# A change to a kernel

A Trainium2 kernel in raw Bass. Each change is traced through the code before it is run; then its result is given, and at the end why.

## The inputs

From the reference program:

~~~python
kernel_name = 'mk_hybrid_d1_jaxref_r8_61ff16'
~~~

The reference program's inputs, by name, type and shape:

~~~text
L0_attn_a_x: float32 [8, 512, 128]
L0_attn_a_Wq: float32 [128, 128]
L0_attn_a_Wk: float32 [128, 128]
L0_attn_a_Wv: float32 [128, 128]
L0_attn_a_Wbeta: float32 [16, 128]
L0_attn_a_bbeta: float32 [16]
L0_attn_a_Wmix: float32 [16, 128]
L0_attn_a_bmix: float32 [16]
L0_attn_a_Wgate: float32 [8, 128]
L0_attn_a_bgate: float32 [8]
L0_attn_a_Wout: float32 [128, 128]
L0_attn_a_bout: float32 [128]
L0_attn_a_ln_g: float32 [128]
L0_attn_a_ln_b: float32 [128]
L0_attn_b_qkv_w: float32 [384, 128]
L0_attn_b_qkv_b: float32 [384]
L0_attn_b_proj_w: float32 [128, 128]
L0_attn_b_proj_b: float32 [128]
L0_ffn_weight: float32 [128, 128]
~~~

## The kernel

This version passes the check below. Parts that the changes do not touch are left out, as marked.

~~~python
import math
from contextlib import ExitStack
import numpy as np
import concourse.bass as bass
from concourse import mybir
F32 = mybir.dt.float32
BF16 = mybir.dt.bfloat16
ALU = mybir.AluOpType
ACT = mybir.ActivationFunctionType
AX = mybir.AxisListType
B, T, D = 8, 512, 128
P = 128
C = T // P
H, J, DH = 8, 2, 16
HJ = H * J
QUAD = 32
HA, DA = 16, 8
LN_EPS = 1e-5
DEN_EPS = 1e-6
BETA_CAP = math.log(0.9999)
SCALE = 1.0 / math.sqrt(DA)
NEG = -3.0e38
W_Q, W_K, W_V = 0, 128, 256
W_GATES = 384
N_GATES = 2 * HJ + H
W_OUT = W_GATES + N_GATES
W_FFN = W_OUT + D
W_QKV = W_FFN + D
W_PROJ = W_QKV + 3 * D
N_W = W_PROJ + D
N_TOK = 2 * D + N_GATES
V_GATES, V_BOUT, V_LNG, V_LNB, V_QKV = 0, 40, 168, 296, 424
V_PROJ = V_QKV + 3 * D
N_V = V_PROJ + D
C_ID, C_TRI, C_AFTER = 0, 128, 256
C_HEAD = 384
C_SLOPE = C_HEAD + H
C_COS = C_SLOPE + HJ
C_SIN = C_COS + C * DA // 2
N_C = C_SIN + C * DA // 2
PRODUCTS = [(0, 0), (0, 1), (1, 0), (1, 1), (0, 2), (2, 0)]
K_MAX = 96
K_ALL = K_MAX + 3
MAX_GROUPS = [(qt, h, n) for qt, n in enumerate((4, 2, 1, 1)) for h in range(0, HA, n)]
NG = len(MAX_GROUPS)
EXP_GROUPS = [(kt, c0, n) for kt, n in enumerate((1, 1, 2, 4)) for c0 in range(0, 4, n)]
NE = len(EXP_GROUPS)
P_OFF = [0, 512, 896, 1152]
P_LEN = 1280
SCAN_STEPS = 91
MID_STEPS = 45
ATTN_STEPS = 21
SCAN_PHASES = 29
AT_VALUES = 84
def at_scan(phase):
    return 97.0 * phase / SCAN_PHASES
def at_chunk(c, s):
    return at_scan(9 + 4 * (c + 1) + s)
def at_mid(n):
    return 1 + 5.0 * n
def at_max(n):
    return 36.0 * n / NG
def at_minus(n):
    return 36 + n
def at_exp(n):
    return 41 + 40.0 * n / (4 * NE)
def at_tail(n):
    return 82 + 1.9 * n
def interleave(*rows):
    due = [[next(r), i, r] for i, r in enumerate(rows)]
    while due:
        first = min(due, key=lambda d: d[:2])
        place = next(first[2], None)
        if place is None:
            due.remove(first)
        else:
            assert place >= first[0], (place, first[0])
            first[0] = place
def hybrid_block(nc, x, weights, vectors, consts, consts_bf, scratch, out):
    with ExitStack() as ctx:
        def sb(name, shape, dt=F32):
            return ctx.enter_context(nc.sbuf_tensor(name, shape, dt))
        def sem(name):
            return ctx.enter_context(nc.semaphore(name))
        ps = ctx.enter_context(nc.psum_tensor("ps", [P, 8, 512], F32))
# ... lines 86 to 91 left out
        half = sb("half", [P, C])
        x0 = sb("x0", [P, C, D])
        xb = sb("xb", [P, C, D])
        xnb = sb("xnb", [P, C, D])
        x1 = sb("x1", [P, C, D])
        x2 = sb("x2", [P, C, D])
        xk = sb("xk", [P, C, D])
        class Norm:
            def __init__(self, side):
                self.xn = sb(side + "_xn", [P, C, D])
                self.xnt = sb(side + "_xnt", [P, T])
                self.stats = sb(side + "_stats", [P, C, 6])
                self.mv = sb(side + "_mv", [P, 5, C])
                self.mean = sb(side + "_mean", [P, C])
                self.ve = sb(side + "_ve", [P, C])
                self.rstd = sb(side + "_rstd", [P, C])
        sn, mn, an = Norm("scan"), Norm("mid"), Norm("attn")
        qT = sb("qT", [P, T])
        kT = sb("kT", [P, T])
# ... lines 111 to 153 left out
        mT = sb("mT", [P, T], BF16)
# ... lines 155 to 166 left out
        xn_scan = sem("xn_scan")
# ... lines 168 to 196 left out
        y_ready = sem("y_ready")
        xb_ready = sem("xb_ready")
        mid_step = sem("mid_step")
        var_mid = sem("var_mid")
# ... lines 201 to 204 left out
        out_ps = sem("out_ps")
        x1_ready = sem("x1_ready")
        ffn_ps = sem("ffn_ps")
        x2_ready = sem("x2_ready")
        qkv_ps = sem("qkv_ps")
        qkv_ready = sem("qkv_ready")
        rope_pool = sem("rope_pool")
        rope_ready = sem("rope_ready")
        qkt_ps = sem("qkt_ps")
        part0 = sem("part0")
        res1 = sem("res1")
        part1 = sem("part1")
        part2 = sem("part2")
        va_ready = sem("va_ready")
        spilled = sem("spilled")
        attn_step = sem("attn_step")
        xk_ready = sem("xk_ready")
        stacked = sem("stacked")
        max_ps = sem("max_ps")
        max_done = sem("max_done")
        mparts_ready = sem("mparts_ready")
        mt_ps = sem("mt_ps")
        mt_ready = sem("mt_ready")
        mstacked = sem("mstacked")
        sc_ps = sem("sc_ps")
        probs_ready = sem("probs_ready")
        pv_ps = sem("pv_ps")
        ot_ready = sem("ot_ready")
        ctx_ps = sem("ctx_ps")
        ctx_ready = sem("ctx_ready")
        ct_ps = sem("ct_ps")
        ct_ready = sem("ct_ready")
        proj_ps = sem("proj_ps")
        var_attn = sem("var_attn")
# ... lines 239 to 244 left out
        stored = sem("stored")
        out_free = sem("out_free")
        ident = cst[:, C_ID:C_ID + P]
        tri = cst[:, C_TRI:C_TRI + P]
        after = cst[:, C_AFTER:C_AFTER + P]
# ... lines 250 to 254 left out
        PS_MID, PS_A, PS_B, PS_PV = 4, 5, 6, 7
        def tiles(ap):
            return ap.rearrange("o (c p) d -> p (o c) d", p=P)
        def row_vector(col):
            return vec[:, col:col + D].unsqueeze(1).broadcast_to([P, C, D])
        def token_bank(n):
            return ps[:, n, :].rearrange("p (c d) -> p c d", d=D)
        def rotation():
            xa = qkv[:, :, 0:2 * D].rearrange("p c (h e) -> p c h e", e=DA)
            cs = [cst[:, n:n + C * DA // 2].rearrange("p (c e) -> p c e", c=C).unsqueeze(2)
                  .broadcast_to([P, C, 2 * HA, DA // 2]) for n in (C_COS, C_SIN)]
            return xa[:, :, :, 0:DA // 2], xa[:, :, :, DA // 2:], cs[0], cs[1]
        def decays_of(c):
            return dec[:, c % 2, :, :].rearrange("p (h j) t -> p h j t", j=J)
        def decayed_scores(eng, c, h0):
            return eng.tensor_tensor(am[:, h0:h0 + 4, :, :], decays_of(c)[:, h0:h0 + 4],
                                     gm[:, h0:h0 + 4, :].unsqueeze(2).broadcast_to([P, 4, J, P]), ALU.mult)
        def run(scan, mid, attn, eng):
            interleave(scan(0, True))
            interleave(scan(1, False), mid(0, True))
            with eng.Fori(0, B - 2) as b:
                interleave(scan(b + 2, False), mid(b + 1, False), attn(b))
            interleave(mid(B - 1, False), attn(B - 2))
            interleave(attn(B - 1))
        block = ctx.enter_context(nc.Block())
        @block.sync
        def _(sp):
            sp.dma_start(x0[:, :, :], tiles(x[0:1])).then_inc(x_in, 16)
            sp.dma_start(cst[:, :], consts).then_inc(loaded, 16)
            sp.dma_start(w[:, :], weights).then_inc(loaded, 16)
            sp.dma_start(vec[:, :], vectors.partition_broadcast(P)).then_inc(loaded, 16)
            sp.dma_start(cbf[:, :], consts_bf).then_inc(loaded, 16)
            sp.sem_inc(out_free, 1)
            def next_x(f):
                sp.wait_ge(xb_ready, f * 2 + 2)
                sp.dma_start(x0[:, :, :], tiles(x[bass.ds(f + 1, 1)])).then_inc(x_in, 16)
            def spill(m):
                for part, ready in enumerate((part0, part1, part2)):
                    sp.wait_ge(ready, m * 2 + 2)
                    sp.dma_start(scratch[part], parts[:, part, :]).then_inc(spilled, 16)
            def stack(m, first=False):
                sp.wait_ge(spilled, m * 48 + 48)
                if not first:
                    sp.wait_ge(sc_ps, m * 4 * NE)
                for n, (pq, pk) in enumerate(PRODUCTS):
                    for side, (dst, part) in enumerate(((qs, pq), (ks, pk))):
                        src = scratch[part, :, side * T:(side + 1) * T].rearrange("(h d) t -> d h t", d=DA)
                        sp.dma_start(dst[n * DA:(n + 1) * DA, :, :], src).then_inc(stacked, 16)
            def stack_maxima(b):
                sp.wait_ge(mt_ready, b + 1)
                for part in range(3):
                    sp.dma_start(qs[K_MAX + part:K_MAX + part + 1, :, :],
                                 mT[part * HA:(part + 1) * HA, :]).then_inc(mstacked, 16)
            def store(b):
                sp.wait_ge(out_ready, b + 2)
                sp.dma_start(tiles(out[bass.ds(b, 1)]), xk[:, :, :]).then_inc(stored, 16)
                sp.wait_ge(stored, b * 16 + 16)
                sp.sem_inc(out_free, 1)
            next_x(0)
            spill(0)
            stack(0, True)
            next_x(1)
            with sp.Fori(0, B - 3) as b:
                stack_maxima(b)
                spill(b + 1)
                next_x(b + 2)
                stack(b + 1)
                store(b)
            for b in (B - 3, B - 2):
                stack_maxima(b)
                spill(b + 1)
                stack(b + 1)
                store(b)
            stack_maxima(B - 1)
            store(B - 1)
        @block.gpsimd
        def _(pool):
            pool.memset(half[:, :], -0.5).then_inc(setup, 1)
            pool.memset(vg[:, :, :, :], 0.0).then_inc(setup, 1)
            pool.memset(va[:, :, :, :], 0.0).then_inc(setup, 1)
            pool.memset(state[:, :, :, :, :], 0.0).then_inc(setup, 1)
            pool.memset(qs[:, :, :], 0.0).then_inc(setup, 1)
            pool.memset(ks[:, :, :], 0.0).then_inc(setup, 1)
# ... lines 338 to 344 left out
            def rsqrt(ready, value, nb, done):
                pool.wait_ge(ready, value)
                pool.tensor_tensor(nb.rstd[:, :], nb.ve[:, :], half[:, :], ALU.pow).then_inc(done, 1)
            def scan(f, first):
                def triangles(c, h):
                    if c >= 1:
                        pool.wait_ge(e_ps, f * 16 + 4 * (c - 1) + 2 * (h + 1))
                    pool.tensor_tensor(
                        ae[:, H * h:H * h + H, :],
                        alog[:, c, H * h:H * h + H].unsqueeze(2).broadcast_to([P, H, P]),
                        tri.unsqueeze(1).broadcast_to([P, H, P]), ALU.mult).then_inc(ae_ready, 1)
                yield at_scan(0)
                rsqrt(var_scan, f + 1, sn, rstd_scan)
                yield at_scan(7)
                pool.wait_ge(log_ready, f + 1)
                triangles(0, 0)
                triangles(0, 1)
                for c in range(-1, C):
                    if c >= 0:
                        yield at_chunk(c, 0)
                        pool.wait_ge(gm_ready, f * 8 + 2 * c + 2)
                        pool.wait_ge(dec_ready, f * 16 + 4 * c + 4)
                        decayed_scores(pool, c, 4).then_inc(am_pool, 1)
                    if c + 2 < C:
                        yield at_chunk(c, 1)
                        triangles(c + 2, 0)
                        yield at_chunk(c, 2)
                        triangles(c + 2, 1)
                yield at_chunk(C - 1, 3)
                pool.wait_ge(xn_scan, f + 1)
                if not first:
                    pool.wait_ge(x1_ready, f)
                pool.tensor_tensor(xb[:, :, :], x0[:, :, :], row_vector(V_LNB), ALU.add).then_inc(xb_ready, 1)
                pool.tensor_tensor(xnb[:, :, :], sn.xn[:, :, :], row_vector(V_BOUT), ALU.add).then_inc(xb_ready, 1)
            def mid(m, first):
                yield at_mid(1)
                rsqrt(var_mid, m * 3 + 1, mn, rstd_mid)
                yield at_mid(3)
                rsqrt(var_mid, m * 3 + 2, mn, rstd_mid)
                yield at_mid(5)
                rsqrt(var_mid, m * 3 + 3, mn, rstd_mid)
                yield at_mid(9)
                pool.wait_ge(qkv_ready, m * 4 + 4)
                lo, hi, cos, sin = rotation()
                pool.tensor_tensor(ro[:, 0], hi, sin, ALU.mult).then_inc(rope_pool, 1)
                pool.tensor_tensor(ro[:, 1], lo, sin, ALU.mult).then_inc(rope_pool, 1)
            def attn(b):
                yield at_max(0)
                pool.wait_ge(x2_ready, b + 1)
                pool.wait_ge(out_free, b + 1)
                pool.tensor_tensor(xk[:, :, :], x2[:, :, :], row_vector(V_PROJ), ALU.add).then_inc(xk_ready, 1)
                yield at_tail(4)
                rsqrt(var_attn, b + 1, an, rstd_attn)
            run(scan, mid, attn, pool)
        @block.scalar
        def _(act):
            act.wait_ge(loaded, 64)
            def scan(f, first):
                def decays(c, n):
                    act.wait_ge(e_ps, f * 16 + 4 * c + n + 1)
                    act.activation(dec[:, c % 2, 4 * n:4 * n + 4, :], ps[:, n % 2, :], ACT.Exp).then_inc(dec_ready, 1)
                yield at_scan(2)
                act.wait_ge(xnt_ps, f + 1)
                act.activation(sn.xnt[:, :], ps[:, 0, :], ACT.Copy).then_inc(xnt_scan, 1)
                yield at_scan(4)
                act.wait_ge(kv_ps, f + 1)
                act.activation(ek, ps[:, 2:4, :].rearrange("p a (c n) -> p (a c) n", n=2 * D)[:, :, 0:D],
                               ACT.Exp).then_inc(elu_exp, 1)
                yield at_scan(5)
                act.wait_ge(gates_in, f + 1)
                act.activation(gex[:, :, 0:2 * HJ], gin[:, :, :], ACT.Exp).then_inc(gates_abs, 1)
                act.activation(gex[:, :, 2 * HJ:], gates[:, :, 2 * HJ:], ACT.Exp, scale=-1.0).then_inc(gates_exp, 1)
                act.wait_ge(gates_abs, f + 1)
                act.activation(bln[:, :, :], gex[:, :, 0:HJ], ACT.Ln, bias=1.0).then_inc(gates_exp, 1)
                yield at_scan(6)
                for n in range(2):
                    act.wait_ge(qk_ps, f * 2 + n + 1)
                    act.activation(eq[:, n, :], ps[:, n, :], ACT.Exp).then_inc(elu_exp, 1)
                for c in range(-1, C):
                    if c + 1 < C:
                        yield at_chunk(c, 0)
                        decays(c + 1, 0)
                        decays(c + 1, 1)
                    yield at_chunk(c, 1)
                    if c >= 0:
                        act.wait_ge(y_ps, f * C + c + 1)
                        act.activation(yT[:, :, :, :], ps[:, 3, :], ACT.Copy).then_inc(y_sb, 1)
                    if c + 1 < C:
                        act.wait_ge(pre_ps, f * C + c + 2)
                        act.activation(pdec[:, :, :], ps[:, 2, 0:J * P], ACT.Exp).then_inc(pdec_ready, 1)
                        decays(c + 1, 2)
                        decays(c + 1, 3)
            def mid(m, first):
                def turn_out(k, dst):
                    act.wait_ge(turned, m * 3 + k)
                    act.activation(dst, ps[:, PS_MID, :], ACT.Copy).then_inc(turned_sb, 1)
                def first_part(side):
                    act.wait_ge(qkt_ps, m * 2 + side + 1)
                    act.activation(parts[:, 0, side * T:side * T + T], ps[:, PS_MID, :], ACT.Copy).then_inc(part0, 1)
                def second_part(side):
                    act.wait_ge(res1, m * 2 + side + 1)
                    act.activation(parts[:, 1, side * T:side * T + T], resid[:, side, :], ACT.Copy).then_inc(part1, 1)
                yield at_mid(0)
                turn_out(1, ynt)
                yield at_mid(4)
                turn_out(2, mn.xnt[:, :])
                yield at_mid(6)
                turn_out(3, mn.xnt[:, :])
                yield at_mid(11)
                first_part(0)
                yield at_mid(12)
                first_part(1)
                second_part(0)
                yield at_mid(13)
                second_part(1)
            def attn(b):
                yield at_minus(2)
                act.wait_ge(mt_ps, b + 1)
                act.activation(mT[:, :], ps[:, PS_A, :].bitcast(BF16)[:, 0:T], ACT.Copy).then_inc(mt_ready, 1)
                for g in range(4):
                    for k, (kt, c0, m) in enumerate(EXP_GROUPS):
                        n = g * NE + k
                        yield at_exp(n)
                        width = T - kt * P
                        if g >= 1:
                            act.wait_ge(pv_ps, b * 16 + 4 * (g - 1) + kt + 1)
                        act.wait_ge(sc_ps, b * 4 * NE + n + 1)
                        act.activation(pT[:, c0:c0 + m, P_OFF[kt]:P_OFF[kt] + width],
                                       ps[:, PS_A + n % 2, 0:m * width].rearrange("p (m n) -> p m n", n=width),
                                       ACT.Exp, scale=SCALE).then_inc(probs_ready, 1)
                        if g >= 1 and k == 2:
                            act.wait_ge(pv_ps, b * 16 + 4 * g)
                            act.activation(oT[:, g - 1, :], ps[:, PS_PV, :], ACT.Copy).then_inc(ot_ready, 1)
                yield at_tail(0)
                act.wait_ge(pv_ps, b * 16 + 16)
                act.activation(oT[:, 3, :], ps[:, PS_PV, :], ACT.Copy).then_inc(ot_ready, 1)
                yield at_tail(2)
                act.wait_ge(ct_ps, b + 1)
                act.activation(cT, ps[:, PS_PV, :], ACT.Copy).then_inc(ct_ready, 1)
                yield at_tail(6)
                act.wait_ge(xnt_ps_attn, b + 1)
                act.activation(an.xnt[:, :], ps[:, PS_B, :], ACT.Copy).then_inc(xnt_attn, 1)
            run(scan, mid, attn, act)
        @block.tensor
        def _(pe):
            pe.wait_ge(loaded, 64)
            pe.wait_ge(setup, 9)
            pe.wait_ge(sign_ready, 1)
            def turn(dst, src):
                for c in range(C):
                    mm = pe.transpose(ps[:, dst, c * P:(c + 1) * P], src[:, c, :], ident)
                return mm
            def project(src, col, dst, width=D):
                for c in range(C):
                    mm = pe.matmul(ps[:, dst, c * width:(c + 1) * width], src[:, c * P:(c + 1) * P], col,
                                   start=True, stop=True)
                return mm
            def scan(f, first):
                def exponents(c, n):
                    if n % 2 == 0:
                        pe.wait_ge(ae_ready, f * 8 + 2 * c + n // 2 + 1)
                        if c == 0 and n == 0:
                            pe.wait_ge(qk_ready, f + 1)
                    m = 4 * c + n
                    if m >= 2:
                        pe.wait_ge(dec_ready, f * 16 + m - 1)
                    pe.matmul(ps[:, m % 2, :], after, ae[:, 4 * n:4 * n + 4, :],
                              start=True, stop=True).then_inc(e_ps, 1)
                def products(c, g):
                    if g == 0:
                        pe.wait_ge(pdec_ready, f * C + c + 1)
                        pe.wait_ge(km_ready, f * C + c + 1)
                    else:
                        pe.wait_ge(gm_ready, f * 8 + 2 * c + 1)
                    for i in range(4):
                        mm = pe.matmul(ps[:, 2, i * P:(i + 1) * P], kM[:, 4 * g + i, :],
                                       qT[:, c * P:(c + 1) * P], start=True, stop=True)
                    mm.then_inc(g_ps, 1)
                yield at_scan(2)
                pe.wait_ge(xn_scan, f + 1)
                turn(0, sn.xn).then_inc(xnt_ps, 1)
                yield at_scan(3)
                pe.wait_ge(xnt_scan, f + 1)
                project(sn.xnt, w[:, W_GATES:W_GATES + N_GATES], 1, N_GATES).then_inc(gates_ps, 1)
                for c in range(C):
                    mm = pe.matmul(ps[:, 2 + c // 2, (c % 2) * 2 * D:(c % 2 + 1) * 2 * D],
                                   sn.xnt[:, c * P:(c + 1) * P], w[:, W_K:W_K + 2 * D], start=True, stop=True)
                mm.then_inc(kv_ps, 1)
                yield at_scan(5)
                pe.matmul(ps[:, 0, :], w[:, W_Q:W_Q + D], sn.xnt[:, :], start=True, stop=True).then_inc(qk_ps, 1)
                pe.wait_ge(gates_in, f + 1)
                pe.matmul(ps[:, 1, :], w[:, W_K:W_K + D], sn.xnt[:, :], start=True, stop=True).then_inc(qk_ps, 1)
                for c in range(-1, C):
                    yield at_chunk(c, 0)
# ... lines 539 to 567 left out
                    if c + 1 < C:
# ... lines 569 to 577 left out
                        exponents(c + 1, 3)
                    yield at_chunk(c, 2)
                    if c >= 0:
                        pe.wait_ge(y_sb, f * C + c + 1)
# ... lines 582 to 586 left out
                    if c + 1 < C:
                        products(c + 1, 0)
                        yield at_chunk(c, 3)
                        products(c + 1, 1)
            def mid(m, first):
                yield at_mid(0)
                pe.wait_ge(y_ready, m * C + C)
                turn(PS_MID, ytok).then_inc(turned, 1)
                yield at_mid(1)
                pe.wait_ge(turned_sb, m * 3 + 1)
                project(ynt, w[:, W_OUT:W_OUT + D], PS_MID).then_inc(out_ps, 1)
                yield at_mid(4)
                pe.wait_ge(xn_mid, m * 2 + 1)
                turn(PS_MID, mn.xn).then_inc(turned, 1)
                yield at_mid(5)
                pe.wait_ge(turned_sb, m * 3 + 2)
                project(mn.xnt, sgn[:, :], PS_MID).then_inc(ffn_ps, 1)
                yield at_mid(6)
                pe.wait_ge(xn_mid, m * 2 + 2)
                turn(PS_MID, mn.xn).then_inc(turned, 1)
                for c in range(C):
                    yield at_mid(7 + 0.5 * c)
                    if c == 0:
                        pe.wait_ge(turned_sb, m * 3 + 3)
                    else:
                        pe.wait_ge(qkv_ready, m * 4 + c)
                    pe.matmul(ps[:, PS_MID, 0:3 * D], mn.xnt[:, c * P:(c + 1) * P], w[:, W_QKV:W_QKV + 3 * D],
                              start=True, stop=True).then_inc(qkv_ps, 1)
                for side in range(2):
                    yield at_mid(11 + side)
                    if side == 0:
                        pe.wait_ge(rope_ready, m + 1)
                    else:
                        pe.wait_ge(res1, m * 2 + 1)
                    for c in range(C):
                        mm = pe.transpose(ps[:, PS_MID, c * P:(c + 1) * P], qr[:, c, side * D:(side + 1) * D], ident)
                    mm.then_inc(qkt_ps, 1)
            def attn(b):
                for n, (qt, h0, m) in enumerate(MAX_GROUPS):
                    yield at_max(n)
                    if n == 0:
                        pe.wait_ge(out_ready, b + 1)
                        pe.wait_ge(stacked, (b + 1) * (16 * 2 * len(PRODUCTS)))
                    if n >= 3:
                        pe.wait_ge(max_done, b * NG + n - 2)
                    width = (qt + 1) * P
                    for i in range(m):
                        o = ps[:, PS_A + n % 3, i * width:(i + 1) * width]
                        pe.matmul(o, qs[0:K_MAX, h0 + i, qt * P:(qt + 1) * P], ks[0:K_MAX, h0 + i, 0:width],
                                  start=True, stop=False, skip_group_check=True)
                        mm = pe.matmul(o[:, qt * P:(qt + 1) * P], ident_bf, future_qk,
                                       start=False, stop=True, skip_group_check=True)
                    mm.then_inc(max_ps, 1)
                yield at_minus(1)
                pe.wait_ge(mparts_ready, b + 1)
                for c in range(C):
                    mm = pe.transpose(ps[:, PS_A, :].bitcast(BF16)[:, c * P:(c + 1) * P],
                                      mparts[:, c, :], ident_bf)
                mm.then_inc(mt_ps, 1)
                def scores(n):
                    g, (kt, c0, m) = n // NE, EXP_GROUPS[n % NE]
                    if n >= 2:
                        pe.wait_ge(probs_ready, b * 4 * NE + n - 1)
                    width = T - kt * P
                    for i in range(m):
                        h = 4 * g + c0 + i
                        o = ps[:, PS_A + n % 2, i * width:(i + 1) * width]
                        pe.matmul(o, ks[0:K_ALL, h, kt * P:(kt + 1) * P], qs[0:K_ALL, h, kt * P:T],
                                  start=True, stop=False, skip_group_check=True)
                        mm = pe.matmul(o[:, 0:P], ident_bf, future_kq, start=False, stop=True, skip_group_check=True)
                    mm.then_inc(sc_ps, 1)
                def values(g, kt):
                    last = max(k for k, e in enumerate(EXP_GROUPS) if e[0] == kt)
                    pe.wait_ge(probs_ready, b * 4 * NE + g * NE + last + 1)
                    if kt == 0 and g >= 1:
                        pe.wait_ge(ot_ready, b * 4 + g)
                    for i in range(4):
                        q = QUAD * i
                        mm = pe.matmul(ps[q:q + QUAD, PS_PV, kt * P:T], va[:, kt, 4 * g + i, :],
                                       pT[:, i, P_OFF[kt]:P_OFF[kt] + T - kt * P],
                                       start=(kt == 0), stop=(kt == C - 1), skip_group_check=True,
                                       tile_position=(0, q))
                    mm.then_inc(pv_ps, 1)
                yield at_minus(4)
                pe.wait_ge(mstacked, b * 48 + 48)
                pe.wait_ge(va_ready, b + 1)
                scores(0)
                for n in range(4 * NE):
                    yield at_exp(n)
                    if n + 1 < 4 * NE:
                        scores(n + 1)
                    kt, c0, m = EXP_GROUPS[n % NE]
                    if c0 + m == 4:
                        values(n // NE, kt)
                for c in range(C):
                    yield at_tail(1 + 0.25 * c)
# ... lines 683 to 686 left out
                    for g in range(4):
                        mm = pe.transpose(ps[:, PS_A + c % 2, g * P:(g + 1) * P], oT[:, g, c * P:(c + 1) * P], ident)
                    mm.then_inc(ctx_ps, 1)
                yield at_tail(2)
                pe.wait_ge(ctx_ready, b * 4 + 4)
                turn(PS_PV, ctxt).then_inc(ct_ps, 1)
                yield at_tail(3)
                pe.wait_ge(ct_ready, b + 1)
                project(cT, w[:, W_PROJ:W_PROJ + D], PS_A).then_inc(proj_ps, 1)
                yield at_tail(6)
                pe.wait_ge(xn_attn, b + 1)
                turn(PS_B, an.xn).then_inc(xnt_ps_attn, 1)
                yield at_tail(7)
                pe.wait_ge(xnt_attn, b + 1)
                project(an.xnt, sgn[:, :], PS_PV).then_inc(ffn_attn, 1)
            run(scan, mid, attn, pe)
        @block.vector
        def _(dve):
            dve.wait_ge(loaded, 64)
            dve.tensor_scalar(sgn_neg[:, :], w[:, W_FFN:W_FFN + D], 0.0, None, ALU.is_lt).then_inc(scan_step, 1)
            dve.sem_inc(out_ready, 1)
            dve.wait_ge(scan_step, 1)
            dve.scalar_tensor_tensor(sgn[:, :], w[:, W_FFN:W_FFN + D], 0.0, sgn_neg[:, :],
                                     ALU.is_gt, ALU.subtract).then_inc(sign_ready, 1)
            dve.wait_ge(setup, 9)
            class Steps:
                def __init__(self, step_sem, before):
                    self.sem, self.before, self.n = step_sem, before, 0
                def counted(self, ins):
                    self.n += 1
                    ins.then_inc(self.sem, 1)
                def settle(self):
                    dve.wait_ge(self.sem, self.before + self.n)
                def step(self, ins):
                    self.counted(ins)
                    self.settle()
            def over_features(ap, n):
                return ap.unsqueeze(2).broadcast_to([P, ap.shape[1], n])
            def norm_stats(s, src, nb):
                for c in range(C):
                    s.counted(dve.bn_stats(nb.stats[:, c, :], src[:, c, :]))
                s.settle()
                m0, m1, v0, v1 = nb.stats[:, :, 1], nb.stats[:, :, 4], nb.stats[:, :, 2], nb.stats[:, :, 5]
                s.counted(dve.tensor_tensor(nb.mv[:, 0, :], m0, m1, ALU.add))
                s.counted(dve.tensor_tensor(nb.mv[:, 1, :], m0, m1, ALU.subtract))
                s.step(dve.tensor_tensor(nb.mv[:, 2, :], v0, v1, ALU.add))
                s.counted(dve.tensor_scalar(nb.mean[:, :], nb.mv[:, 0, :], 0.5, None, ALU.mult))
                s.counted(dve.scalar_tensor_tensor(nb.mv[:, 3, :], nb.mv[:, 1, :], 0.25, nb.mv[:, 1, :],
                                                   ALU.mult, ALU.mult))
                s.step(dve.tensor_scalar(nb.mv[:, 4, :], nb.mv[:, 2, :], 1.0 / D, LN_EPS, ALU.mult, ALU.add))
                return dve.tensor_tensor(nb.ve[:, :], nb.mv[:, 3, :], nb.mv[:, 4, :], ALU.add)
            def norm_apply(s, src, nb):
                for c in range(C):
                    ins = dve.tensor_scalar(nb.xn[:, c, :], src[:, c, :], nb.mean[:, c:c + 1], nb.rstd[:, c:c + 1],
                                            ALU.subtract, ALU.mult)
                    if c < C - 1:
                        s.counted(ins)
                return ins
            def scan(f, first):
                s = Steps(scan_step, f * SCAN_STEPS + 1)
                counted, step, settle = s.counted, s.step, s.settle
                yield at_scan(0)
                dve.wait_ge(x_in, f * 16 + 16)
                norm_stats(s, x0, sn).then_inc(var_scan, 1)
                yield at_scan(1)
                dve.wait_ge(rstd_scan, f + 1)
                norm_apply(s, x0, sn).then_inc(xn_scan, 1)
                yield at_scan(4)
                dve.wait_ge(gates_ps, f + 1)
# ... lines 756 to 809 left out
                def by_head(c):
                    for h in range(H):
                        ins = dve.tensor_scalar(kM[:, h, :], kT[:, c * P:(c + 1) * P], headmask[:, h:h + 1], None,
                                                ALU.mult)
                        if h < H - 1:
                            counted(ins)
                    ins.then_inc(km_ready, 1)
                def masked(c, g):
                    dve.wait_ge(g_ps, f * 8 + 2 * c + g + 1)
                    dve.tensor_tensor(gm[:, 4 * g:4 * g + 4, :], ps[:, 2, :].rearrange("p (h t) -> p h t", t=P),
                                      tri.unsqueeze(1).broadcast_to([P, 4, P]), ALU.mult).then_inc(gm_ready, 1)
                for c in range(-1, C):
# ... lines 822 to 847 left out
                    if c >= 0:
# ... lines 849 to 860 left out
                        dve.tensor_tensor(ytok[:, c, :].rearrange("p (g n) -> p g n", g=2), yj[:, :, 0, :],
                                          yj[:, :, 1, :], ALU.add).then_inc(y_ready, 1)
                    if c + 1 < C:
                        masked(c + 1, 0)
# ... lines 865 to 880 left out
                assert s.n == SCAN_STEPS, s.n
            def mid(m, first):
                s = Steps(mid_step, m * MID_STEPS)
                step = s.step
                yield at_mid(1)
                dve.wait_ge(xb_ready, m * 2 + 2)
                dve.wait_ge(out_ps, m + 1)
                step(dve.tensor_tensor(hres[:, :, :], token_bank(PS_MID), xnb[:, :, :], ALU.add))
# ... lines 889 to 892 left out
                step(dve.tensor_tensor(hres[:, :, :], mn.xn[:, :, :], row_vector(V_LNG), ALU.mult))
                dve.tensor_tensor(x1[:, :, :], hres[:, :, :], xb[:, :, :], ALU.add).then_inc(x1_ready, 1)
                yield at_mid(3)
                dve.wait_ge(x1_ready, m + 1)
                norm_stats(s, x1, mn).then_inc(var_mid, 1)
                yield at_mid(4)
# ... lines 899 to 901 left out
                dve.wait_ge(ffn_ps, m + 1)
                if not first:
                    dve.wait_ge(xk_ready, m)
                dve.tensor_tensor(x2[:, :, :], token_bank(PS_MID), x1[:, :, :], ALU.add).then_inc(x2_ready, 1)
                dve.wait_ge(x2_ready, m + 1)
                norm_stats(s, x2, mn).then_inc(var_mid, 1)
                yield at_mid(6)
                dve.wait_ge(rstd_mid, m * 3 + 3)
                norm_apply(s, x2, mn).then_inc(xn_mid, 1)
                for c in range(C):
                    yield at_mid(7 + 0.5 * c)
                    dve.wait_ge(qkv_ps, m * 4 + c + 1)
                    dve.tensor_tensor(qkv[:, c, :], ps[:, PS_MID, 0:3 * D], vec[:, V_QKV:V_QKV + 3 * D],
                                      ALU.add).then_inc(qkv_ready, 1)
                yield at_mid(10)
                dve.wait_ge(qkv_ready, m * 4 + 4)
# ... lines 918 to 923 left out
                dve.tensor_tensor(xr[:, :, :, DA // 2:], xr[:, :, :, DA // 2:], ro[:, 1],
                                  ALU.add).then_inc(rope_ready, 1)
                def leave_first(side):
                    dve.wait_ge(part0, m * 2 + side + 1)
                    dve.tensor_tensor(resid[:, side, :], ps[:, PS_MID, :], parts[:, 0, side * T:side * T + T],
                                      ALU.subtract).then_inc(res1, 1)
                def third_part(side):
                    dve.wait_ge(part1, m * 2 + side + 1)
                    dve.tensor_tensor(parts[:, 2, side * T:side * T + T], resid[:, side, :],
                                      parts[:, 1, side * T:side * T + T], ALU.subtract).then_inc(part2, 1)
# ... lines 934 to 937 left out
                third_part(0)
                yield at_mid(13)
                third_part(1)
                yield AT_VALUES
                if not first:
                    dve.wait_ge(pv_ps, m * 16)
                dve.tensor_copy(va[:, :, :, 0:DA],
                                qkv[:, :, 2 * D:].rearrange("p c (h e) -> p c h e", e=DA)).then_inc(va_ready, 1)
                assert s.n == MID_STEPS, s.n
            def attn(b):
                s = Steps(attn_step, b * ATTN_STEPS)
                for n, (qt, h0, m) in enumerate(MAX_GROUPS):
                    yield at_max(n)
                    dve.wait_ge(max_ps, b * NG + n + 1)
                    width = (qt + 1) * P
                    dve.tensor_reduce(mrow[:, qt, h0:h0 + m],
                                      ps[:, PS_A + n % 3, 0:m * width].rearrange("p (m k) -> p m k", k=width),
                                      AX.X, ALU.max).then_inc(max_done, 1)
                yield at_minus(0)
                dve.wait_ge(max_done, b * NG + NG)
                s.step(dve.tensor_scalar(mp[:, :, 0, :], mrow[:, :, :], -1.0, None, ALU.mult))
                s.step(dve.scalar_tensor_tensor(mres[:, :, :], mrow[:, :, :], -1.0, mp[:, :, 0, :],
                                                ALU.mult, ALU.subtract))
                s.step(dve.tensor_copy(mp[:, :, 1, :], mres[:, :, :]))
                dve.tensor_tensor(mp[:, :, 2, :], mres[:, :, :], mp[:, :, 1, :],
                                  ALU.subtract).then_inc(mparts_ready, 1)
                for c in range(C):
                    yield at_tail(1 + 0.25 * c)
                    dve.wait_ge(ctx_ps, b * 4 + c + 1)
                    cv = ps[:, PS_A + c % 2, :].rearrange("p (h e) -> p h e", e=QUAD)
                    s.step(dve.reciprocal(crec[:, c, :], cv[:, :, DA]))
                    dve.tensor_tensor(ctxt[:, c, :].rearrange("p (h e) -> p h e", e=DA), cv[:, :, 0:DA],
                                      over_features(crec[:, c, :], DA), ALU.mult).then_inc(ctx_ready, 1)
                yield at_tail(4)
                dve.wait_ge(proj_ps, b + 1)
                dve.wait_ge(xk_ready, b + 1)
                s.step(dve.tensor_tensor(xk[:, :, :], token_bank(PS_A), xk[:, :, :], ALU.add))
                norm_stats(s, xk, an).then_inc(var_attn, 1)
                yield at_tail(5)
                dve.wait_ge(rstd_attn, b + 1)
                norm_apply(s, xk, an).then_inc(xn_attn, 1)
                yield at_tail(8)
                dve.wait_ge(ffn_attn, b + 1)
                dve.tensor_tensor(xk[:, :, :], token_bank(PS_PV), xk[:, :, :], ALU.add).then_inc(out_ready, 1)
                assert s.n == ATTN_STEPS, s.n
            run(scan, mid, attn, dve)
def _alibi_slopes():
    start = 2.0 ** (-2.0 ** (-(math.log2(H) - 3)))
    return np.array([start * start ** i for i in range(H)], np.float32)
def _constants():
    i = np.arange(P)
    c = np.zeros((P, N_C), np.float32)
    c[:, C_ID:C_ID + P] = np.eye(P)
    c[:, C_TRI:C_TRI + P] = i[:, None] <= i[None, :]
    c[:, C_AFTER:C_AFTER + P] = i[:, None] > i[None, :]
# ... lines 993 to 1002 left out
    f[:, 2 * P:] = np.where(i[:, None] > i[None, :], NEG, 0.0)
    return c, f
def kernel(**inputs):
    import concourse.bacc as _bacc
# ... lines 1007 to 1015 left out
    arrays = {"x": np.ascontiguousarray(g[a + "x"]), "weights": weights, "vectors": vectors, "consts": cf,
              "consts_bf": cb.astype(mybir.dt.np(BF16))}
    nc = _bacc.Bacc("TRN2", target_bir_lowering=False, num_devices=1)
    args = {n: nc.dram_tensor(n, v.shape, mybir.dt.from_np(v.dtype), kind="ExternalInput").ap()
            for n, v in arrays.items()}
    scratch = nc.dram_tensor("scratch", (3, P, 2 * T), BF16).ap()
    out = nc.dram_tensor("out", (B, T, D), F32, kind="ExternalOutput").ap()
    hybrid_block(nc, args["x"], args["weights"], args["vectors"], args["consts"], args["consts_bf"], scratch, out)
    r = _run(nc, [arrays], core_ids=[0])
    return r.results[0]["out"]
~~~

## The check

Each version is built for the chip and then run in the instruction-level simulator with its race detector on. The run must end, and the outputs must be finite and agree with the reference within bounds. A version can fail by a data race, a semaphore race, a deadlock, NaN or inf, wrong values, a read of memory that it has not written, or a refusal by the build. The simulator fills memory that was never written with NaN and refuses most reads of bytes that still belong to an earlier tile.

## Change 1, to the kernel above

~~~diff
--- before.py
+++ after.py
@@ -49,23 +49,24 @@
 P_LEN = 1280
 SCAN_STEPS = 91
 MID_STEPS = 45
-ATTN_STEPS = 21
+MAX_STEPS = 3
+ATTN_STEPS = 18
 SCAN_PHASES = 29
-AT_VALUES = 84
+AT_VALUES = 52
 def at_scan(phase):
     return 97.0 * phase / SCAN_PHASES
 def at_chunk(c, s):
     return at_scan(9 + 4 * (c + 1) + s)
 def at_mid(n):
-    return 1 + 5.0 * n
+    return 1 + 3.8 * n
 def at_max(n):
-    return 36.0 * n / NG
+    return 60 + 30.0 * n / NG
 def at_minus(n):
-    return 36 + n
+    return 91 + n
 def at_exp(n):
-    return 41 + 40.0 * n / (4 * NE)
+    return 44.0 * n / (4 * NE)
 def at_tail(n):
-    return 82 + 1.9 * n
+    return 45 + 1.9 * n
 def interleave(*rows):
     due = [[next(r), i, r] for i, r in enumerate(rows)]
     while due:
@@ -217,8 +218,7 @@
         part2 = sem("part2")
         va_ready = sem("va_ready")
         spilled = sem("spilled")
-        attn_step = sem("attn_step")
-        xk_ready = sem("xk_ready")
+        max_step = sem("max_step")
         stacked = sem("stacked")
         max_ps = sem("max_ps")
         max_done = sem("max_done")
@@ -226,6 +226,8 @@
         mt_ps = sem("mt_ps")
         mt_ready = sem("mt_ready")
         mstacked = sem("mstacked")
+        xk_ready = sem("xk_ready")
+        attn_step = sem("attn_step")
         sc_ps = sem("sc_ps")
         probs_ready = sem("probs_ready")
         pv_ps = sem("pv_ps")
@@ -269,12 +271,12 @@
         def decayed_scores(eng, c, h0):
             return eng.tensor_tensor(am[:, h0:h0 + 4, :, :], decays_of(c)[:, h0:h0 + 4],
                                      gm[:, h0:h0 + 4, :].unsqueeze(2).broadcast_to([P, 4, J, P]), ALU.mult)
-        def run(scan, mid, attn, eng):
+        def run(scan, mid, maxima, attn, eng):
             interleave(scan(0, True))
-            interleave(scan(1, False), mid(0, True))
+            interleave(scan(1, False), mid(0, True), maxima(0))
             with eng.Fori(0, B - 2) as b:
-                interleave(scan(b + 2, False), mid(b + 1, False), attn(b))
-            interleave(mid(B - 1, False), attn(B - 2))
+                interleave(scan(b + 2, False), mid(b + 1, False), maxima(b + 1), attn(b))
+            interleave(mid(B - 1, False), maxima(B - 1), attn(B - 2))
             interleave(attn(B - 1))
         block = ctx.enter_context(nc.Block())
         @block.sync
@@ -314,18 +316,18 @@
             spill(0)
             stack(0, True)
             next_x(1)
+            stack_maxima(0)
             with sp.Fori(0, B - 3) as b:
-                stack_maxima(b)
                 spill(b + 1)
+                stack(b + 1)
                 next_x(b + 2)
-                stack(b + 1)
                 store(b)
+                stack_maxima(b + 1)
             for b in (B - 3, B - 2):
-                stack_maxima(b)
                 spill(b + 1)
                 stack(b + 1)
                 store(b)
-            stack_maxima(B - 1)
+                stack_maxima(b + 1)
             store(B - 1)
         @block.gpsimd
         def _(pool):
@@ -370,12 +372,13 @@
                         triangles(c + 2, 0)
                         yield at_chunk(c, 2)
                         triangles(c + 2, 1)
-                yield at_chunk(C - 1, 3)
-                pool.wait_ge(xn_scan, f + 1)
-                if not first:
-                    pool.wait_ge(x1_ready, f)
-                pool.tensor_tensor(xb[:, :, :], x0[:, :, :], row_vector(V_LNB), ALU.add).then_inc(xb_ready, 1)
-                pool.tensor_tensor(xnb[:, :, :], sn.xn[:, :, :], row_vector(V_BOUT), ALU.add).then_inc(xb_ready, 1)
+                    if c == 0:
+                        yield at_chunk(c, 3)
+                        pool.wait_ge(xn_scan, f + 1)
+                        if not first:
+                            pool.wait_ge(x1_ready, f)
+                        pool.tensor_tensor(xb[:, :, :], x0[:, :, :], row_vector(V_LNB), ALU.add).then_inc(xb_ready, 1)
+                        pool.tensor_tensor(xnb[:, :, :], sn.xn[:, :, :], row_vector(V_BOUT), ALU.add).then_inc(xb_ready, 1)
             def mid(m, first):
                 yield at_mid(1)
                 rsqrt(var_mid, m * 3 + 1, mn, rstd_mid)
@@ -388,14 +391,15 @@
                 lo, hi, cos, sin = rotation()
                 pool.tensor_tensor(ro[:, 0], hi, sin, ALU.mult).then_inc(rope_pool, 1)
                 pool.tensor_tensor(ro[:, 1], lo, sin, ALU.mult).then_inc(rope_pool, 1)
+            def maxima(m):
+                yield at_max(NG // 2)
+                pool.wait_ge(x2_ready, m + 1)
+                pool.wait_ge(out_free, m + 1)
+                pool.tensor_tensor(xk[:, :, :], x2[:, :, :], row_vector(V_PROJ), ALU.add).then_inc(xk_ready, 1)
             def attn(b):
-                yield at_max(0)
-                pool.wait_ge(x2_ready, b + 1)
-                pool.wait_ge(out_free, b + 1)
-                pool.tensor_tensor(xk[:, :, :], x2[:, :, :], row_vector(V_PROJ), ALU.add).then_inc(xk_ready, 1)
                 yield at_tail(4)
                 rsqrt(var_attn, b + 1, an, rstd_attn)
-            run(scan, mid, attn, pool)
+            run(scan, mid, maxima, attn, pool)
         @block.scalar
         def _(act):
             act.wait_ge(loaded, 64)
@@ -457,10 +461,11 @@
                 second_part(0)
                 yield at_mid(13)
                 second_part(1)
+            def maxima(m):
+                yield at_minus(2)
+                act.wait_ge(mt_ps, m + 1)
+                act.activation(mT[:, :], ps[:, PS_A, :].bitcast(BF16)[:, 0:T], ACT.Copy).then_inc(mt_ready, 1)
             def attn(b):
-                yield at_minus(2)
-                act.wait_ge(mt_ps, b + 1)
-                act.activation(mT[:, :], ps[:, PS_A, :].bitcast(BF16)[:, 0:T], ACT.Copy).then_inc(mt_ready, 1)
                 for g in range(4):
                     for k, (kt, c0, m) in enumerate(EXP_GROUPS):
                         n = g * NE + k
@@ -484,7 +489,7 @@
                 yield at_tail(6)
                 act.wait_ge(xnt_ps_attn, b + 1)
                 act.activation(an.xnt[:, :], ps[:, PS_B, :], ACT.Copy).then_inc(xnt_attn, 1)
-            run(scan, mid, attn, act)
+            run(scan, mid, maxima, attn, act)
         @block.tensor
         def _(pe):
             pe.wait_ge(loaded, 64)
@@ -621,7 +626,7 @@
                     for c in range(C):
                         mm = pe.transpose(ps[:, PS_MID, c * P:(c + 1) * P], qr[:, c, side * D:(side + 1) * D], ident)
                     mm.then_inc(qkt_ps, 1)
-            def attn(b):
+            def maxima(b):
                 for n, (qt, h0, m) in enumerate(MAX_GROUPS):
                     yield at_max(n)
                     if n == 0:
@@ -643,6 +648,7 @@
                     mm = pe.transpose(ps[:, PS_A, :].bitcast(BF16)[:, c * P:(c + 1) * P],
                                       mparts[:, c, :], ident_bf)
                 mm.then_inc(mt_ps, 1)
+            def attn(b):
                 def scores(n):
                     g, (kt, c0, m) = n // NE, EXP_GROUPS[n % NE]
                     if n >= 2:
@@ -667,7 +673,7 @@
                                        start=(kt == 0), stop=(kt == C - 1), skip_group_check=True,
                                        tile_position=(0, q))
                     mm.then_inc(pv_ps, 1)
-                yield at_minus(4)
+                yield at_exp(0)
                 pe.wait_ge(mstacked, b * 48 + 48)
                 pe.wait_ge(va_ready, b + 1)
                 scores(0)
@@ -699,7 +705,7 @@
                 yield at_tail(7)
                 pe.wait_ge(xnt_attn, b + 1)
                 project(an.xnt, sgn[:, :], PS_PV).then_inc(ffn_attn, 1)
-            run(scan, mid, attn, pe)
+            run(scan, mid, maxima, attn, pe)
         @block.vector
         def _(dve):
             dve.wait_ge(loaded, 64)
@@ -944,8 +950,8 @@
                 dve.tensor_copy(va[:, :, :, 0:DA],
                                 qkv[:, :, 2 * D:].rearrange("p c (h e) -> p c h e", e=DA)).then_inc(va_ready, 1)
                 assert s.n == MID_STEPS, s.n
-            def attn(b):
-                s = Steps(attn_step, b * ATTN_STEPS)
+            def maxima(b):
+                s = Steps(max_step, b * MAX_STEPS)
                 for n, (qt, h0, m) in enumerate(MAX_GROUPS):
                     yield at_max(n)
                     dve.wait_ge(max_ps, b * NG + n + 1)
@@ -961,6 +967,9 @@
                 s.step(dve.tensor_copy(mp[:, :, 1, :], mres[:, :, :]))
                 dve.tensor_tensor(mp[:, :, 2, :], mres[:, :, :], mp[:, :, 1, :],
                                   ALU.subtract).then_inc(mparts_ready, 1)
+                assert s.n == MAX_STEPS, s.n
+            def attn(b):
+                s = Steps(attn_step, b * ATTN_STEPS)
                 for c in range(C):
                     yield at_tail(1 + 0.25 * c)
                     dve.wait_ge(ctx_ps, b * 4 + c + 1)
@@ -980,7 +989,7 @@
                 dve.wait_ge(ffn_attn, b + 1)
                 dve.tensor_tensor(xk[:, :, :], token_bank(PS_PV), xk[:, :, :], ALU.add).then_inc(out_ready, 1)
                 assert s.n == ATTN_STEPS, s.n
-            run(scan, mid, attn, dve)
+            run(scan, mid, maxima, attn, dve)
 def _alibi_slopes():
     start = 2.0 ** (-2.0 ** (-(math.log2(H) - 3)))
     return np.array([start * start ** i for i in range(H)], np.float32)
~~~

### Trace

1. Diff, hunk by hunk.
- Constants: `MAX_STEPS = 3`, `ATTN_STEPS = 18`, `AT_VALUES = 52`; `at_mid`, `at_max`, `at_minus`, `at_exp`, `at_tail` get new places.
- Semaphores: `max_step` is new; `xk_ready` and `attn_step` are declared later.
- `run`: a fourth row, `maxima`, runs one batch ahead of `attn`.
- sync: `stack_maxima(0)` goes to the prologue, `stack_maxima(b + 1)` to the end of each trip; `stack` precedes `next_x`.
- gpsimd scan: `xb`/`xnb` move to `c == 0`. gpsimd `maxima(m)` takes the `xk` addition at `at_max(NG // 2)`.
- scalar: the `mT` copy from bank 5 moves to `maxima`.
- tensor: the max groups (banks 5, 6, 7) and the `mparts` transpose move to `maxima(b)`; `attn` starts at `at_exp(0)`.
- vector: the reductions and `mp` go to `maxima(b)` on `max_step`; `attn` keeps the tail.

2. Numbers. `MAX_GROUPS` gives 2 + 4 + 8 + 8, so NG = 22. `EXP_GROUPS` gives 4 + 4 + 2 + 1, so NE = 11 and 4*NE = 44; hence `at_exp(n)` = n, with last place 43. `at_max(n)` = 60 + 1.364n: 60 first, 61.36 next, 88.6 last. `at_minus(0)` = 91. `at_tail(8)` = 45 + 15.2 = 60.2. `at_mid(13)` = 50.4, below 52. Places within each row ascend, so the `assert place >= first[0]` of `interleave` holds on the printed rows.

3. Step counts. Vector `maxima` has three `s.step` calls before the `mparts_ready` write: 3 = `MAX_STEPS`. `attn` has 4 reciprocals, 1 `xk` addition, and in `norm_stats` 4 + 3 + 3 = 10, which gives 15; `norm_apply` counts C - 1 = 3, giving 18. Both asserts hold, and no wait needs the old 21.

4. Are `qs` and `ks` overwritten while `attn(b)` still reads them? `stack(b + 1)` waits `sp.wait_ge(sc_ps, m * 4 * NE)`, with m = 1 that is 44, all scores of `attn(0)`. `maxima(1)` on the tensor queue waits `stacked` at 2 * 192. The rows 96 to 98 are written by `stack_maxima(1)` behind `mt_ready`, which itself follows that `stacked` wait. The two batches are kept apart by the `sc_ps` wait.

5. Prologue: can `maxima(0)` run? It waits `out_ready` >= 1, met by `dve.sem_inc(out_ready, 1)`, and `stacked` >= 192, from `stack(0, True)`. Tensor group 0 raises `max_ps` to 1, the vector reduction raises `max_done`, and groups 3 onward wait for it. `mt_ps` reaches 1, the `mT` copy follows, and `stack_maxima(0)` fills `mstacked` to 48. There is no `attn` row here, so nothing competes. `next_x(1)` ahead of it needs `xb_ready` 4 from `scan(1)`, which needs `x1_ready` 1 from `mid(0)`; no link back to `maxima(0)`.

6. Is `xb`/`xnb` early unsafe? At `c == 0` (place 97*16/29 = 53.5) the pool waits `xn_scan` f + 1 and, past the first, `x1_ready` f. `mid(f - 1)` has by then consumed both: `x1` is the last reader of `xb`, and the `hres` reader of `xnb` is an earlier counted step. Closed by `pool.wait_ge(x1_ready, f)`.

7. First loop trip, b = 0, rows `scan(2)`, `mid(1)`, `maxima(1)`, `attn(0)`. Banks 5, 6 and 7 are shared between the tail of `attn(0)` and the max groups of `maxima(1)`. What separates them? Tensor group 0 has `pe.wait_ge(out_ready, b + 1)`, called with b + 1 = 1, so it waits `out_ready` >= 2. The value stands at 1 after the start-up `sem_inc`. The next printed increment is the last line of vector `attn(0)`: `dve.tensor_tensor(xk..., token_bank(PS_PV), ...).then_inc(out_ready, 1)`. `store(b)` waiting `out_ready` at b + 2 agrees with that count. So no bank conflict can arise: the group starts only after `attn(0)` has finished.

8. Does the vector queue reach that increment? It sits behind `yield at_tail(8)`, place 60.2. Vector `maxima(1)` has its first segment behind `yield at_max(0)`, place 60. `interleave` takes `min(due, key=lambda d: d[:2])` and runs that generator to its next yield. After the `at_tail(5)` segment (54.5) the `attn` row stands at 60.2 and the `maxima` row at 60, so the `maxima` segment is emitted first. That segment is `dve.wait_ge(max_ps, b * NG + n + 1)` with b = 1, n = 0: `max_ps` >= 23, then the reduction. Its next place, 61.36, comes after 60.2, so exactly one segment is out of order.

9. Following the wait: `max_ps` is 22 after `maxima(0)`. The 23rd increment comes from the tensor engine's group 0 of `maxima(1)`, which is held at `out_ready` >= 2. The increment to 2 is on the vector queue behind the wait for 23. The Trainium skill states the VectorE queue is strict FIFO, so the later addition cannot overtake. Tensor waits on vector and vector on tensor. The tensor side's own order (tail 7 at 58.3 before 60) does not help, since `ffn_attn` is raised but its consumer is blocked.

10. Could anything else raise `out_ready` or `max_ps`? No printed line does; the omitted parts of `mid`, `scan` and `attn` are not guessed at, and an additional increment would break the b + 2 wait of `store`.

11. Other places, briefly. The pool `xk` for batch 1 at place 75 waits `x2_ready` 2 and `out_free` 2; the latter needs `store(0)`, also blocked by the same cycle. Vector `mid(1)` waits `xk_ready` 1, produced in the prologue. The `va` copy at 52 waits `pv_ps` 16, whose producers end at place 43 on the tensor queue and do not need the vector tail. `scores(0)` of `attn(0)` overwrites bank 5 only behind `mstacked` 48, which follows the `mT` copy.

12. Weighing: up to the first loop trip the printed orderings hold. Then the cycle of steps 7 to 9 is fixed by emission order and met on every schedule. The forecast is a hang in trip b = 0, with vector waiting for `max_ps` 23 and tensor for `out_ready` 2.

Verdict before the run: it deadlocks (chance of passing: 3 in 100).

### Result

The version deadlocked.

~~~text
DeadlockException: Deadlock detected!
simulate(): machine quiescent with 19 timeline(s) still parked — deadlock:
  core 0 I-2490: parked on SemWait { wait: SyncWait { sync_type: semaphore, id: 185, ant_name: Some("out_ready"), wait_mode: sem_ge_reg, wait_value: None, wait_reg: Some("PE_tmp_2199") }, receive_overhead_ns: 12 }
  core 0 I-388: parked on SemWait { wait: SyncWait { sync_type: semaphore, id: 122, ant_name: Some("e_ps"), wait_mode: sem_ge_reg, wait_value: None, wait_reg: Some("Pool_tmp_385") }, receive_overhead_ns: 35 }
  core 0 I-4701: parked on SemWait { wait: SyncWait { sync_type: semaphore, id: 162, ant_name: Some("max_ps"), wait_mode: sem_ge_reg, wait_value: None, wait_reg: Some("DVE_tmp_4698") }, receive_overhead_ns: 7 }
[cut]
~~~

## Trying a fix

Steps 7 to 9 found it: PE is parked on `out_ready` and DVE on `max_ps`, while Pool's `e_ps` likely follows from the stalled queues; the message is cut there. `at_max(0)` = 60 must come after `at_tail(8)` = 60.2; moving only that formula suffices.

~~~diff
--- before.py
+++ after.py
@@ -61,5 +61,5 @@
     return 1 + 3.8 * n
 def at_max(n):
-    return 60 + 30.0 * n / NG
+    return 61 + 29.0 * n / NG
 def at_minus(n):
     return 91 + n
~~~

The vector queue now emits the `out_ready` addition at 60.2 before the `max_ps` wait at 61. The last max group stands at 61 + 29 * 21 / 22 = 88.7, below `at_minus(0)` = 91; the pool's `xk` addition goes to 75.5, after `store(b)` can free it. No count or buffer changes. The remaining risk is a fault hidden behind the first trip, in left-out lines or in the reordered sync queue, whose printed waits all run forward. Chance of passing: 87 in 100.

The patched version passed the check.

The run confirms that moving `at_max` past `at_tail(8)` cures the deadlock, and that no second fault showed; it was not run on a chip. The patch keeps the whole change and shifts only emission places. The forecast's "29 * 21 / 22 = 88.7" is false: NG is 44, so the last group stands at 61 + 29 * 43 / 44 = 89.3, still below 91.

## Why change 1 failed

The rule is in-order issue: the Trainium skill's PSUM page calls the VectorE queue strict FIFO, so a wait at its head also holds back every increment emitted after it. In the passing kernel the max groups and the tail were one `attn` generator, so one batch's tail always preceded the next batch's groups. The cycle is in program order, so a chip would hang too (not run).

The trace in hindsight. The forecast of a hang was right, and steps 7 to 9 decided it, through the places 60 and 60.2 and the two waits. Step 2 is false on NG: `range(0, HA, n)` runs over HA = 16 heads, so the groups are 4 + 8 + 16 + 16 = 44, not 22. Hence in the failing version `at_max(1)` is 60.68 and the last group's place 89.3 (steps 2 and 8 have 61.36, step 2 also 88.6). `max_ps` is 44 after `maxima(0)`, so the vector wait is for 45, not the 23 of steps 8, 9 and 12. The cycle is the same, because the first segment still stands at 60, before 60.2; 60.68 is still after 60.2, so only the first segment is out of order.

Recounted and right: 4*NE = 44, `at_tail(5)` = 54.5, `at_tail(7)` = 58.3, 15 + 3 = 18 steps, and `at_max(NG // 2)` = 75. Step 10 set the left-out lines aside; the parked waits show that no hidden increment rescues the cycle. The doubts on `qs`, `xb` and `va` in steps 4, 6 and 11 are settled only so far as the patched version, which keeps that code, passed the simulator.

To carry over. When a generator is split into rows merged by place numbers, compare the last place of one batch's row with the first place of the next batch's on each engine: an in-order queue must not receive a wait ahead of the increment which that wait depends on through another engine.
